# A change to a kernel

A Trainium2 kernel in raw Bass. Each change is traced through the code before it is run; then its result is given, and at the end why.

## The inputs

From the reference program:

~~~python
kernel_name = 'mk_xattn_ffn_d2_seqx_r8_f5d6c7'
~~~

The reference program's inputs, by name, type and shape:

~~~text
x: float32 [16, 100, 256]
ctx_512: float32 [16, 1444, 64]
L0_xattn_Wq: float32 [2048, 256]
L0_xattn_w_kc_q: float32 [16, 128, 192]
L0_xattn_w_kc_kv: float32 [16, 128, 64]
L0_xattn_W_qr: float32 [16, 192, 64]
L0_xattn_W_kr: float32 [16, 64, 64]
L0_xattn_Wo: float32 [256, 2048]
L0_ffn_router_w: float32 [8, 256]
L0_ffn_Wg: float32 [8, 688, 256]
L0_ffn_Wu: float32 [8, 688, 256]
L0_ffn_Wd: float32 [8, 256, 688]
L1_xattn_Wq: float32 [256, 256]
L1_xattn_Wkv_expand: float32 [512, 64]
L1_xattn_Wout: float32 [256, 256]
L1_ffn_gate_w: float32 [16, 256]
L1_ffn_w1: float32 [16, 256, 176]
L1_ffn_w2: float32 [16, 176, 256]
L1_ffn_sw1: float32 [1, 256, 176]
L1_ffn_sw2: float32 [1, 176, 256]
~~~

## The kernel

This version passes the check below. Parts that the changes do not touch are left out, as marked.

~~~python
from contextlib import ExitStack
import concourse.bass as bass
from concourse import mybir
ALU = mybir.AluOpType
ACT = mybir.ActivationFunctionType
F32 = mybir.dt.float32
F32R = mybir.dt.float32r
BF16 = mybir.dt.bfloat16
U32 = mybir.dt.uint32
AX = mybir.AxisListType
P = 128
B, S, D = 16, 100, 256
SK, DC = 1444, 64
H = 16
# ... lines 15 to 19 left out
HALF = DQ // 2
# ... lines 21 to 24 left out
E0, E1 = 8, 16
TOK = 256
TOK1 = P
# ... lines 28 to 34 stand in the diff
        self.banks = ctx.enter_context(nc.psum_tensor("banks", [P, 8, PSUM_COLS], F32))
        self.psum = [self.banks[:, i, :] for i in range(8)]
        self.stats = fixed(ctx, nc, "stats", [S, B, 6])
# ... lines 38 to 40 left out
    def sem(self, name):
        self.sems.append(self.nc.alloc_semaphore(name=name))
        return self.sems[-1]
# ... lines 44 to 47 left out
def fixed(ctx, nc, name, shape, dtype=F32):
    return ctx.enter_context(nc.sbuf_tensor(name, shape, dtype))
def as_f32(ap):
    return ap.bitcast(F32)
def layernorm(core, tag, X, XN, ident, XH, XL, known=0, loads=None, first=None):
    nc, psum = core.nc, core.psum
    with ExitStack() as ctx:
# ... lines 55 to 62 left out
        with nc.Block() as block:
            @block.sync
            def _(sp):
                if loads:
                    loads(sp)
            @block.vector
            def _(v):
# ... lines 70 to 86 left out
                nc.vector.scalar_tensor_tensor(var, diff, 0.25, sq, ALU.mult, ALU.add).then_inc(var_ready, 1)
# ... lines 88 to 94 left out
                for b in range(B):
                    nc.vector.tensor_scalar(XN[:, b, :], X[:, b, :], small[:, 0, b:b + 1], small[:, 3, b:b + 1],
                                            ALU.subtract, ALU.mult).then_inc(xn_ready, 1)
# ... lines 98 to 103 left out
            def _(act):
                act.wait_ge(var_ready, 1)
                nc.scalar.activation(small[:, 2, :], small[:, 1, :], ACT.Sqrt).then_inc(std_ready, 1)
                if first:
                    first[1](act)
                for n in range(NC * KD):
                    c, k = divmod(n, KD)
                    act.wait_ge(turned, n + 1)
                    nc.scalar.activation(XH[:, k, c * CH:(c + 1) * CH], psum[n][:, 0:CH], ACT.Copy).then_inc(hi_ready, 1)
            @block.tensor
            def _(pe):
                if first:
                    first[0](pe)
                for n in range(NC * KD):
                    c, k = divmod(n, KD)
                    pe.wait_ge(xn_ready, (c + 1) * CB)
                    for t in range(CB):
                        last = nc.tensor.transpose(psum[n][:, t * S:(t + 1) * S],
                                                   XN[:, c * CB + t, k * P:(k + 1) * P], ident[0:S, 0:S])
                    last.then_inc(turned, 1)
# ... lines 124 to 133 left out
        self.dram = dram
# ... lines 135 to 144 left out
        dram = self.dram
# ... lines 146 to 151 left out
def fold_weights(core, w, AH, AL, M2, BB):
# ... lines 153 to 160 left out
    with nc.Block() as block:
        @block.tensor
        def _(pe):
            pe.wait_ge(w.in_q, 32)
            for h in range(H):
                if h >= 2:
                    pe.wait_ge(a_lo, h - 1)
                for k in range(KD):
                    last = nc.tensor.matmul(psum[h % 2][:, k * DQ:(k + 1) * DQ], wq[:, h, k * P:(k + 1) * P],
                                            wkq[:, h, :], start=True, stop=True)
                last.then_inc(a_ready, 1)
            pe.wait_ge(w.in_r, 32)
            pe.wait_ge(w.in_o, 32)
            for h in range(H):
                if h >= 2:
                    pe.wait_ge(m_out, h - 1)
                    pe.wait_ge(b_out, h - 1)
                for half in range(2):
                    nc.tensor.matmul(psum[2 + h % 2][0:HALF, half * DC:(half + 1) * DC],
                                     wqr[:, h, half * HALF:(half + 1) * HALF], wkr[:, h, :], start=True, stop=True)
                nc.tensor.matmul(psum[4 + h % 2][0:DC, 0:D], wkv[:, h, :], wo[:, h, :],
                                 start=True, stop=True).then_inc(mb_ready, 1)
        @block.scalar
        def _(act):
            for h in range(H):
                act.wait_ge(a_ready, h + 1)
                nc.scalar.activation(AH[:, :, h, :], psum[h % 2][:, 0:KD * DQ].rearrange("p (k q) -> p k q", k=KD),
                                     ACT.Copy).then_inc(a_hi, 1)
            for h in range(H):
                act.wait_ge(mb_ready, h + 1)
                nc.scalar.activation(BB[(h % 2) * DC:(h % 2 + 1) * DC, h // 2, :], psum[4 + h % 2][0:DC, 0:D],
                                     ACT.Copy).then_inc(b_out, 1)
        @block.vector
        def _(v):
            for h in range(H):
                v.wait_ge(a_hi, h + 1)
                nc.vector.tensor_tensor(AL[:, :, h, :], psum[h % 2][:, 0:KD * DQ].rearrange("p (k q) -> p k q", k=KD),
                                        as_f32(AH[:, :, h, :]), ALU.subtract).then_inc(a_lo, 1)
            for h in range(H):
# ... lines 200 to 208 stand in the diff
        prod = fixed(ctx, nc, "rope_prod", [HALF, 2, 4, CH])
        rot = fixed(ctx, nc, "rotated", [HALF, TURNS, 2, CH])
        out_h = fixed(ctx, nc, "q_out_h", [P, SLOTS, CH], F32R)
        out_l = fixed(ctx, nc, "q_out_l", [P, SLOTS, CH], F32R)
        zeros = fixed(ctx, nc, "zeros", [P, 14, D])
        zeros_set = core.sem("lq_zeros")
        cleared = core.sem("lq_cleared")
# ... lines 216 to 223 left out
        sent = [core.sem(f"lq_sent{i}") for i in range(SLOTS)]
        with nc.Block() as block:
            @block.sync
# ... lines 227 to 234 stand in the diff
                    for j in range(HP):
                        sp.wait_ge(lo_done, c * HP + (BUFS + j + 1))
                        for row, part in enumerate((out_h, out_l)):
                            for o in range(2):
                                sp.dma_start(queries[c * CB:(c + 1) * CB].rearrange("b p h s -> p h b s")[row * DC:(row + 1) * DC, 2 * j + o],
                                             as_f32(part[o * DC:(o + 1) * DC, j % SLOTS, :]).rearrange("p (b s) -> p b s", b=CB)
# ... lines 241 to 247 stand in the diff
                    pe.wait_ge(rot_done, c * H + (BUFS + 2 * j + 2))
                    pe.wait_ge(lo_done, c * HP + (j + 1))
                    for half in range(2):
                        for o in range(2):
                            h = 2 * j + o
                            last = nc.tensor.matmul(psum[4 + j % 2][o * DC:(o + 1) * DC, 0:CH], M2[:, half, h, :],
# ... lines 254 to 256 left out
                for n in range(NC * H):
                    c, h = divmod(n, H)
                    pe.wait_ge(mul_done, n + 1)
                    for half in range(2):
                        last = split_products(nc, psum[2 * (h % 2) + half][0:HALF, 0:CH],
                                              [(AH[:, k, h, half * HALF:(half + 1) * HALF],
                                                AL[:, k, h, half * HALF:(half + 1) * HALF],
                                                XH[:, k, c * CH:(c + 1) * CH], XL[:, k, c * CH:(c + 1) * CH]) for k in range(KD)])
# ... lines 265 to 269 left out
            def _(v):
                v.memset(zeros[:], 0.0).then_inc(zeros_set, 1)
# ... lines 272 to 295 left out
            def _(pool):
                pool.sem_inc(rot_done, BUFS)
                for c in range(NC):
                    for h in range(H):
                        pool.wait_ge(mul_half, c * H + (h + 1))
                        if h % 2 == 0:
                            pool.wait_ge(qq_ready, c * HP + (h // 2 + 1))
                        for half in range(2):
                            if half:
                                pool.wait_ge(mul_done, c * H + (BUFS + h + 1))
                            last = nc.gpsimd.tensor_tensor(rot[:, h % TURNS, half, :], prod[:, h % 2, 2 * half, :],
                                                           prod[:, h % 2, 2 * half + 1, :], ALU.add)
                        last.then_inc(rot_done, 1)
            @block.scalar
            def _(act):
                for c in range(NC):
                    for j in range(HP):
                        act.wait_ge(qq_ready, c * HP + (TURNS // 2 + j + 1))
                        act.wait_ge(sent[j % SLOTS], c * (64 * HP // SLOTS) + (16 + 64 * (j // SLOTS)))
                        nc.scalar.activation(out_h[:, j % SLOTS, :], psum[4 + j % 2][:, 0:CH], ACT.Copy).then_inc(hi_done, 1)
def latent_attention(core, dram, X, ident, queries, recips, BB):
    nc, psum, banks = core.nc, core.psum, core.banks
    BUFS = 3
# ... lines 319 to 337 left out
    with ExitStack() as ctx:
# ... lines 339 to 348 left out
        R = fixed(ctx, nc, "R", [P, EB, 2, CH])
# ... lines 350 to 397 left out
        def query_loads(sp, b, r):
            sp.dma_start(as_f32(QS[r][:, 0:H * S]), queries[b].rearrange("p h s -> p (h s)")).then_inc(q_in[r], 16)
            sp.dma_start(as_f32(QB[r][DC:, 0:H * S]),
                         queries[b].rearrange("p h s -> p (h s)")[0:DC]).then_inc(q_in[r], 16)
# ... lines 402 to 418 left out
        def rotate_part(eng, ops, b, i):
# ... lines 420 to 425 left out
            if i < 4:
                row = i // 2
                ins = ops.tensor_tensor(raw[:, row, half], raw[:, row, half], ropeT[:, row, half], ALU.mult)
            elif i < 6:
                a, z = (i - 4) * DC // 2, (5 - i) * DC // 2
                ins = ops.tensor_tensor(prodk[:, :, a:a + DC // 2], rawk[:, :, z:z + DC // 2],
                                        ropek[:, 1, :, a:a + DC // 2], ALU.mult)
            elif i == 6:
                parts_done(6)
                ins = ops.tensor_tensor(rawk[:], rawk[:], ropek[:, 0], ALU.mult)
            elif i < 9:
                half = slice((i - 7) * KR, (i - 6) * KR)
                parts_done(4)
                ins = ops.tensor_tensor(raw[:, 0, half], raw[:, 0, half], raw[:, 1, half], ALU.add)
            elif i == 9:
                parts_done(7)
                ins = ops.tensor_tensor(KV[r][:], rawk[:], prodk[:], ALU.add)
            else:
# ... lines 444 to 446 left out
                ins = ops.tensor_tensor(KB[r][DC:, half], raw[DC:, 0, half], as_f32(KH[r][DC:, half]), ALU.subtract)
# ... lines 448 to 470 left out
        def turn_max(pe, b):
            pe.wait_ge(nm_ready, b_val(b) + 1)
            nc.tensor.transpose(psum[MISC][0:QT, 0:P], NM[:, :], ident[:, :]).then_inc(turned, 1)
# ... lines 474 to 481 left out
        def reduce_pair(v, b, i):
# ... lines 483 to 486 left out
            nc.vector.tensor_reduce(PM[:, 2 * i:2 * i + n], banks[:, k:k + n, 0:KW], AX.X, ALU.max).then_inc(red_done, 1)
# ... lines 488 to 493 left out
        def sum_even(v, b, n):
# ... lines 495 to 500 left out
            elif t < KT - 1:
                ins = nc.vector.tensor_tensor(acc, acc, tile_of(n, 0), ALU.add)
            else:
                if b is not FIRST:
                    v.wait_ge(sum_done, b_val(b) * 2 + (p - 1))
                ins = nc.vector.tensor_tensor(ES[:, p, 0, :], acc, tile_of(n, 0), ALU.add)
            ins.then_inc(even_sum, 1)
        def sum_odd(pool, b, n):
# ... lines 509 to 519 left out
            nc.gpsimd.tensor_tensor(out, first, tile_of(n, 1), ALU.add).then_inc(odd_sum, 1)
# ... lines 521 to 540 left out
        def divide(v, b):
# ... lines 542 to 544 left out
            nc.vector.tensor_tensor(CT[:].rearrange("p h s -> p (h s)"), CU[b_mod(b)][:].rearrange("p g c -> p (g c)"),
                                    RS[:].rearrange("p h s -> p (h s)"), ALU.mult).then_inc(ct_ready, 1)
# ... lines 547 to 551 left out
        def add_output(v, b):
            v.wait_ge(out_ready, b_val(b) + 2)
            x = X[:, b_val(b), :]
            nc.vector.tensor_tensor(x, psum[MISC][0:S, 0:D], x, ALU.add).then_inc(res_done, 1)
# ... lines 556 to 572 left out
        with nc.Block() as block:
            @block.sync
            def _(sp):
# ... lines 576 to 601 left out
            def _(pool):
                pool.wait_ge(consts, 32)
                pool.wait_ge(pads, BUFS)
                pool.wait_ge(k_ready, 1)
                for i in range(ROT - 1):
                    rotate_part(pool, nc.gpsimd, FIRST + 1, i)
                def step(b, has_next, has_keys):
                    for n in range(NS):
                        sum_odd(pool, b, n)
                        if n in ROT_AT and has_keys:
                            if n == ROT_AT[9]:
                                pool.wait_ge(av_done, b_val(b) * NS + EB)
                            rotate_part(pool, nc.gpsimd, b + 2, ROT_AT.index(n))
                steps(pool, step)
            @block.scalar
            def _(act):
# ... lines 618 to 655 left out
            def _(pe):
# ... lines 657 to 725 left out
            def _(v):
# ... lines 727 to 753 left out
                def step(b, has_next, has_keys):
                    for n in range(NS):
# ... lines 756 to 769 left out
                        if n == 2 * OUT_AT + 2 and b is not FIRST:
# ... lines 771 to 781 left out
class RouterInputs:
    NAMES = ("router", "iota", "steps", "below", "order", "tri")
    def __init__(self, core, ctx, dram, tag, E):
        nc = core.nc
        self.dram, self.tag = dram, tag
        self.router = fixed(ctx, nc, tag + "wr", [P, KD, E])
        self.iota = fixed(ctx, nc, tag + "iota", [S, E])
        self.steps = fixed(ctx, nc, tag + "steps", list(dram[tag + "steps"].shape))
        self.below = fixed(ctx, nc, tag + "below", [S, E, E])
        self.order = fixed(ctx, nc, tag + "order", list(dram[tag + "order"].shape))
        self.tri = fixed(ctx, nc, tag + "tri", [S, S])
        self.tiles_of = (self.router, self.iota, self.steps, self.below, self.order, self.tri)
# ... lines 794 to 797 left out
class Chain:
    def __init__(self, eng, sem):
        self.eng, self.sem, self.done = eng, sem, 0
    def apart(self, ins):
        self.done += 1
        ins.then_inc(self.sem, 1)
    def catch_up(self):
        self.eng.wait_ge(self.sem, self.done)
# ... lines 806 to 812 stand in the diff
    LISTED = inputs.order.shape[1]
    with ExitStack() as ctx:
        iota, below, tri = inputs.iota, inputs.below, inputs.tri
        steps = fixed(ctx, nc, tag + "tok_steps", [S, FULL])
# ... lines 817 to 822 stand in the diff
        sc = fixed(ctx, nc, tag + "sc", [S, B, E])
        top = fixed(ctx, nc, tag + "top", [S, B, 8])
        idx = fixed(ctx, nc, tag + "idx", [S, B, 8], U32)
        idf = fixed(ctx, nc, tag + "idf", [S, B, 8])
        one = fixed(ctx, nc, tag + "one", [S, B, E])
        two = fixed(ctx, nc, tag + "two", [S, B, E])
        both = fixed(ctx, nc, tag + "both", [S, B + 1, E], BF16)
        place = fixed(ctx, nc, tag + "place", [S, B, E])
        over = fixed(ctx, nc, tag + "over", [S, E, FULL])
        used = fixed(ctx, nc, tag + "used", [S, E])
        before = fixed(ctx, nc, tag + "before", [S, E, E])
# ... lines 834 to 845 left out
        chosen = core.sem(tag + "chosen")
        ranked = core.sem(tag + "ranked")
# ... lines 848 to 853 stand in the diff
                pe.wait_ge(parts, 1)
                for c in range(NC):
                    cols = slice(c * CH, (c + 1) * CH)
                    todo = [(w[:, k, :], x[:, k, cols]) for k in range(KD) for x in (XH, XL) for w in (WH, WL)]
                    for n, (lhs, rhs) in enumerate(todo):
                        last = nc.tensor.matmul(psum[2 + c][:, 0:CH], lhs, rhs, start=n == 0, stop=n == len(todo) - 1)
                    last.then_inc(flat_ready, 1)
                for b in range(B):
                    if b % CB == 0:
                        pe.wait_ge(flat_in, b // CB + 1)
                    last = nc.tensor.transpose(psum[0][0:S, b * E:(b + 1) * E], flat[:, b * S:(b + 1) * S], ident[0:E, 0:E])
                last.then_inc(scores, 1)
                pe.wait_ge(chosen, 1)
                nc.tensor.matmul(psum[1][0:S, 0:(B + 1) * E], trib[:], both[:].rearrange("p b e -> p (b e)"),
                                 start=True, stop=False)
                for b in range(B):
                    later = B - b
# ... lines 871 to 876 stand in the diff
                    act.wait_ge(flat_ready, c + 1)
                    nc.scalar.activation(flat[:, c * CH:(c + 1) * CH], psum[2 + c][0:E, 0:CH], ACT.Copy).then_inc(flat_in, 1)
                if grouped:
                    act.wait_ge(scores, 1)
                    nc.scalar.activation(sc[:].rearrange("p b e -> p (b e)"), psum[0][0:S, 0:B * E],
                                         ACT.Sigmoid).then_inc(given, 1)
                else:
                    act.wait_ge(asked, 1)
                    nc.scalar.activation(w[:, 1, :], w[:, 0, :], ACT.Exp).then_inc(given, 1)
            @block.vector
            def _(v):
# ... lines 888 to 891 left out
                v.wait_ge(inputs.loaded, 16 * len(inputs.NAMES))
                do(vec.tensor_copy(WH[:, :, 0:E], inputs.router[:]))
                vec.tensor_tensor(WL[:, :, 0:E], inputs.router[:], as_f32(WH[:, :, 0:E]), ALU.subtract).then_inc(parts, 1)
                vec.tensor_scalar(steps[:], inputs.order[:, 0:FULL], float(tok), None, ALU.mult)
# ... lines 896 to 901 stand in the diff
                do(vec.memset(both[:, B:, :], 0.0))
                if grouped:
# ... lines 904 to 906 left out
                    for n, (i, j) in enumerate(pairs):
                        do.apart(vec.tensor_tensor(sums[:, :, :, n], g[:, :, :, i], g[:, :, :, j], ALU.add))
                    do.catch_up()
                    do(vec.tensor_reduce(gs[:], sums[:], AX.X, ALU.max))
                    for i in range(G):
                        this = gs[:, :, i:i + 1]
                        if i:
                            do.apart(vec.tensor_tensor(ahead[:, :, i, 0:i], gs[:, :, 0:i], this.to_broadcast([S, B, i]), ALU.is_ge))
                        if i + 1 < G:
                            do.apart(vec.tensor_tensor(ahead[:, :, i, i + 1:], gs[:, :, i + 1:],
                                                       this.to_broadcast([S, B, G - 1 - i]), ALU.is_gt))
                    do.catch_up()
                    do(vec.tensor_reduce(rank[:], ahead[:], AX.X, ALU.add))
                    do(vec.tensor_scalar(rank[:], rank[:], 2.0, None, ALU.is_lt))
                    for i in range(G):
                        do.apart(vec.tensor_tensor(g[:, :, :, i], g[:, :, :, i], rank[:], ALU.mult))
# ... lines 923 to 926 left out
                for b in range(B):
                    do.apart(vec.max(top[:, b, :], sc[:, b, :]))
                do.catch_up()
                for b in range(B):
                    do.apart(vec.max_index(idx[:, b, :], top[:, b, :], sc[:, b, :]))
                do.catch_up()
                do(vec.tensor_copy(idf[:], idx[:]))
                for n, hot in enumerate((one, two)):
                    do.apart(vec.tensor_tensor(hot[:], iota[:].rearrange("p (o e) -> p o e", o=1).to_broadcast([S, B, E]),
                                         idf[:, :, n:n + 1].to_broadcast([S, B, E]), ALU.is_equal))
                do.catch_up()
                vec.tensor_tensor(both[:, 0:B, :], one[:], two[:], ALU.add).then_inc(chosen, 1)
# ... lines 939 to 974 left out
def experts(core, dram, tag, X, XN, ident, slots, w, tile_expert, rows_in, rows_out, E, NU, TR, NT, tiles, first_tile, BUFS,
            finish):
    nc, psum = core.nc, core.psum
    I = TR * NT
    HT = TOK // P
# ... lines 980 to 982 left out
    RING = 4
    LOOPS, REST = divmod(tiles - max(first_tile, 1), BUFS)
    assert REST >= 1 and max(first_tile - 1, 0) % BUFS == 0 and BUFS * NT % HB == 0 and YB + BUFS <= 8
    with ExitStack() as ctx:
# ... lines 987 to 992 left out
        xg = [fixed(ctx, nc, f"{tag}xg{u}", [P, HT, D]) for u in range(BUFS)]
        xh = [fixed(ctx, nc, f"{tag}xh{u}", [P, KD, TOK], F32R) for u in range(BUFS)]
        xl = [fixed(ctx, nc, f"{tag}xl{u}", [P, KD, TOK], F32R) for u in range(BUFS)]
        ys = [fixed(ctx, nc, f"{tag}ys{u}", [P, HT, D]) for u in range(BUFS)]
# ... lines 997 to 1000 left out
        back = fixed(ctx, nc, tag + "back", [S, RING, 2, D])
        shared = fixed(ctx, nc, tag + "shared", [S, B, D]) if first_tile else None
        scattered = core.sem(tag + "scattered")
        w_in = [core.sem(f"{tag}w_in{u}") for u in range(BUFS)]
        x_in = [core.sem(f"{tag}x_in{u}") for u in range(BUFS)]
# ... lines 1006 to 1017 left out
        y_done = core.sem(tag + "y")
        stored = [core.sem(f"{tag}stored{u}") for u in range(BUFS)]
        back_in = [core.sem(f"{tag}back{i}") for i in range(RING)]
# ... lines 1021 to 1023 left out
        def steps(eng, body):
# ... lines 1025 to 1029 left out
            base = max(first_tile, 1)
# ... lines 1031 to 1040 left out
        with nc.Block() as block:
            @block.sync
            def _(sp):
# ... lines 1044 to 1057 left out
                def load_rows(k, u):
                    sp.wait_ge(turned, k + 1)
                    sp.dma_start(xg[u][:], rows_in[bass.ts(k, TOK)].rearrange("(j p) d -> p j d", p=P)).then_inc(x_in[u], 16)
                def store(k, u):
                    sp.wait_ge(y_done, k + (BUFS + 1))
                    sp.dma_start(rows_out[bass.ts(k, TOK)].rearrange("(j p) d -> p j d", p=P), ys[u][:]).then_inc(stored[u], 16)
# ... lines 1064 to 1067 left out
                for k in range(HEAD):
                    if k >= BUFS:
                        load_weights(k, k % BUFS)
                    if k == first_tile:
                        sp.wait_ge(scattered, 16 * 2 * B)
# ... lines 1073 to 1086 left out
                if first_tile:
                    sp.dma_start(shared[:], rows_out[0:B * S].rearrange("(b s) d -> s b d", b=B)).then_inc(shared_in, 16)
# ... lines 1089 to 1092 left out
            def _(pool):
                def scatter(i):
                    n, b = divmod(i, B)
                    pool.indirect_dma_start(rows_in[:, :], bass.IndirectOffsetOnAxis(slots[:, n, b:b + 1], 0),
                                            XN[:, b, :], None).then_inc(scattered, 16)
                SHARE = -(-2 * B // max(first_tile - 3, 1))
                for k in range(first_tile):
                    for i in range(SHARE * k, min(SHARE * (k + 1), 2 * B)):
                        scatter(i)
                if not first_tile:
                    for i in range(2 * B):
                        scatter(i)
                for u, s in enumerate(stored):
                    pool.wait_ge(s, 16 * (1 + len(range(u, tiles, BUFS))))
                for b in range(B):
                    if b >= RING:
                        pool.wait_ge(added, b - RING + 1)
                    for n in range(2):
                        pool.indirect_dma_start(back[:, b % RING, n, :], None, rows_out[0:tiles * TOK, :],
                                                bass.IndirectOffsetOnAxis(slots[:, n, b:b + 1], 0)).then_inc(back_in[b % RING], 16)
            @block.tensor
            def _(pe):
                pe.sem_inc(down_done, BUFS * NT)
                pe.sem_inc(turned, BUFS)
                def turn(k, u, m):
                    pe.wait_ge(x_in[u], m * 16 + 16)
# ... lines 1119 to 1136 left out
                def down(k, u, t):
                    pe.wait_ge(hl_ready, k * NT + (HB + t + 1))
                    pe.wait_ge(dl_ready, k * NT + (BUFS * NT + t + 1))
                    if t == 0:
                        pe.wait_ge(y_done, k + 1)
# ... lines 1142 to 1163 left out
            def _(act):
# ... lines 1165 to 1217 left out
            def _(v):
# ... lines 1219 to 1222 left out
                v.sem_inc(y_done, BUFS)
# ... lines 1224 to 1228 left out
                def weights_low(k, u, part):
                    v.wait_ge(w_hi, k * (KD + 1) + (part + 1))
                    ins = nc.vector.tensor_tensor(UL[u][:, part], stage_u[u][:, part], as_f32(UH[u][:, part]), ALU.subtract)
# ... lines 1232 to 1237 left out
                def sums_out(k, u, m):
                    v.wait_ge(down_done, k * NT + (BUFS * NT + NT))
                    v.wait_ge(stored[u], m * 16 + 16)
                    nc.vector.tensor_copy(ys[u][:].rearrange("p j d -> p (j d)"), psum[YB + u][:, 0:HT * D]).then_inc(y_done, 1)
                def step(k, u, m):
                    def hidden(t):
# ... lines 1244 to 1246 left out
                        nc.vector.tensor_tensor(HF[:, b, :], psum[b][0:TR, TOK:2 * TOK], G[:, b, :], ALU.mult).then_inc(h_ready, 1)
# ... lines 1248 to 1281 left out
                if first_tile:
                    v.wait_ge(shared_in, 16)
                    nc.vector.tensor_tensor(X[:], X[:], shared[:], ALU.add).then_inc(first_in, 1)
                    v.wait_ge(first_in, 1)
                for b in range(B):
                    v.wait_ge(back_in[b % RING], 32 * (b // RING + 1))
                    for n in range(2):
                        ins = nc.vector.scalar_tensor_tensor(X[:, b, :], back[:, b % RING, n, :], w[:, 2 + n, b:b + 1],
                                                             X[:, b, :], ALU.mult, ALU.add)
# ... lines 1291 to 1296 left out
def gated_moe(core, dram, X, ident, rows_in, rows_out):
    nc = core.nc
    tag, tiles = "m0_", most_tiles(E0)
    with ExitStack() as ctx:
        XN = fixed(ctx, nc, tag + "XN", [S, B, D])
        slots = fixed(ctx, nc, tag + "slots", [S, 2, B], U32)
        w = fixed(ctx, nc, tag + "w", [S, 4, B])
        tile_expert = fixed(ctx, nc, tag + "tile_expert", [S, tiles], U32)
        with ExitStack() as stage:
            XH = fixed(stage, nc, tag + "XH", [P, KD, B * S], F32R)
            XL = fixed(stage, nc, tag + "XL", [P, KD, B * S], F32R)
            inputs = RouterInputs(core, stage, dram, tag, E0)
            layernorm(core, tag + "ln_", X, XN, ident, XH, XL, B - 1, inputs.load)
            route(core, inputs, tag, ident, XH, XL, E0, slots, w, tile_expert, tiles, TOK, False)
        experts(core, dram, tag, X, XN, ident, slots, w, tile_expert, rows_in, rows_out, E0, 2, 116, 6, tiles, 0, 2, None)
class GroupedWeights:
    I, TR, NT = 176, 88, 2
    def __init__(self, core, ctx, dram):
        nc = core.nc
        self.dram = dram
        self.up = fixed(ctx, nc, "m1_up", [P, E1 + 1, KD, self.I])
        self.down = fixed(ctx, nc, "m1_down", [self.TR, E1 + 1, self.NT, D])
        self.loaded = nc.alloc_semaphore(name="m1_weights")
    def load(self, sp):
        sp.dma_start(self.up[:].rearrange("p e k i -> p e (k i)"),
# ... lines 1322 to 1332 stand in the diff
        XH = fixed(ctx, nc, tag + "XH", [P, KD, B * S], F32R)
        XL = fixed(ctx, nc, tag + "XL", [P, KD, B * S], F32R)
# ... lines 1335 to 1343 stand in the diff
    UP, XB, HB, TB, YB = 0, 0, 2, 4, 6
    NU = NC * NT
    PAIRS = B // 2
    with ExitStack() as ctx:
# ... lines 1348 to 1354 stand in the diff
        ys = fixed(ctx, nc, "g_ys", [P, BUFS, D])
        back = fixed(ctx, nc, "g_back", [S, RING, 2, D])
        scattered = core.sem("g_scattered")
# ... lines 1358 to 1360 left out
        s_hid = core.sem("g_shid")
        s_down = core.sem("g_sdown")
# ... lines 1363 to 1368 stand in the diff
        hid_turned = core.sem("g_hidturned")
        ht_ready = core.sem("g_ht")
        down_done = core.sem("g_down")
        y_done = core.sem("g_y")
        stored = [core.sem(f"g_stored{u}") for u in range(BUFS)]
        back_in = [core.sem(f"g_back{b}") for b in range(B)]
# ... lines 1375 to 1377 left out
        with nc.Block() as block:
            @block.sync
            def _(sp):
# ... lines 1381 to 1416 stand in the diff
                pe.wait_ge(split_lo, KD)
                for n in range(NU):
# ... lines 1419 to 1422 left out
                    split_products(nc, psum[UP + n % 4][0:TR, 0:CH],
                                   [(SH[:, q, part], SL[:, q, part], XH[:, q, cols], XL[:, q, cols])
                                    for q in range(KD)]).then_inc(s_up, 1)
                for m in range(PAIRS):
# ... lines 1427 to 1429 left out
                    for j in range(2):
                        b = 2 * m + j
                        for t in range(NT):
                            last = nc.tensor.matmul(psum[YB + m % 2][0:S, j * D:(j + 1) * D], hidden[:, t, b * S:(b + 1) * S],
                                                    DW[:, E1, t, :], start=t == 0 and j == 0, stop=t == NT - 1 and j == 1)
                    last.then_inc(s_down, 1)
                def turn(k):
                    pe.wait_ge(x_in[k % BUFS], 16 * (k // BUFS + 1))
                    if k >= 2:
                        pe.wait_ge(xt_ready, k - 1)
                    for q in range(KD):
                        last = nc.tensor.transpose(psum[XB + k % 2][:, q * P:(q + 1) * P], xg[:, k % BUFS, q * P:(q + 1) * P],
                                                   ident[:, :])
                    last.then_inc(turned, 1)
                def expert_of(k):
                    return bass.ds(pe.value_load(tile_expert[0:1, k:k + 1], min_val=0, max_val=E1 - 1), 1)
# ... lines 1446 to 1461 left out
                def down(k, e):
                    pe.wait_ge(ht_ready, k + 1)
                    if k >= 2:
                        pe.wait_ge(y_done, k - 1)
# ... lines 1466 to 1483 left out
            def _(act):
                act.wait_ge(weights.loaded, 32)
                for q in range(KD):
                    nc.scalar.activation(SH[:, q], UW[:, E1, q], ACT.Copy).then_inc(split_hi, 1)
# ... lines 1488 to 1497 left out
                def hidden_out(k):
# ... lines 1499 to 1501 left out
                    nc.scalar.activation(ht[:, k % 2].rearrange("p t n -> p (t n)"), psum[TB + k % 2][0:TR, 0:NT * TOK1],
# ... lines 1503 to 1509 left out
            def _(v):
                for q in range(KD):
                    v.wait_ge(split_hi, q + 1)
                    nc.vector.tensor_tensor(SL[:, q], UW[:, E1, q], as_f32(SH[:, q]), ALU.subtract).then_inc(split_lo, 1)
                for m in range(PAIRS):
                    v.wait_ge(s_down, m + 1)
                    rows = X[:, 2 * m:2 * m + 2, :].rearrange("p b d -> p (b d)")
                    nc.vector.tensor_tensor(rows, rows, psum[YB + m % 2][0:S, 0:2 * D], ALU.add).then_inc(s_added, 1)
                def turned_out(k):
                    v.wait_ge(turned, k + 1)
# ... lines 1520 to 1530 stand in the diff
                        turned_out(k + 1)
                    if k >= 2:
# ... lines 1533 to 1539 stand in the diff
                        ins.then_inc(added if n else first_in, 1)
                        if not n:
                            v.wait_ge(first_in, b + 1)
def causal_attention(core, dram, X, ident, later):
    nc, psum = core.nc, core.psum
    HT = H // KD
    SCALE = HD ** -0.5
    with ExitStack() as ctx:
        XH = fixed(ctx, nc, "XH_c", [P, KD, B * S], F32R)
        XL = fixed(ctx, nc, "XL_c", [P, KD, B * S], F32R)
# ... lines 1550 to 1585 left out
        with ExitStack() as stage:
            XN = fixed(stage, nc, "XN_c", [S, B, D])
# ... lines 1588 to 1594 left out
        tiles = [("v", b, 0) for b in range(B)] + [("q", k, c) for c in range(NC) for k in range(KD)]
# ... lines 1596 to 1600 left out
        with nc.Block() as block:
            @block.tensor
            def _(pe):
                for n, (kind, k, c) in enumerate(tiles):
                    if n >= 8:
                        pe.wait_ge(moved_v if n % 2 else moved_a, (n - 8) // 2 + 1)
                    if n == B:
                        pe.wait_ge(parts, 1)
                    out = psum[n % 8]
                    cols = slice(c * CH, (c + 1) * CH)
                    if kind == "q":
                        last = split_products(nc, out[:, 0:CH], [(wqh[:, j, k * P:(k + 1) * P], wql[:, j, k * P:(k + 1) * P],
                                                                  XH[:, j, cols], XL[:, j, cols]) for j in range(KD)])
                    else:
                        last = nc.tensor.matmul(out[0:S, 0:D], lat[:, k * S:(k + 1) * S], wv[:], start=True, stop=True)
                    last.then_inc(proj, 1)
            @block.scalar
            def _(act):
                for n in range(0, len(tiles), 2):
                    act.wait_ge(proj, n + 1)
                    nc.scalar.activation(*place(n), ACT.Copy).then_inc(moved_a, 1)
            @block.vector
            def _(v):
                do = Chain(v, chain)
                v.wait_ge(loaded, 16 * 4)
                do(nc.vector.tensor_copy(wqh[:], wq[:]))
                nc.vector.tensor_tensor(wql[:], wq[:], as_f32(wqh[:]), ALU.subtract).then_inc(parts, 1)
                nc.vector.tensor_copy(maskb[:], mask[:])
                nc.vector.tensor_copy(identb[:], ident[0:S, 0:S])
                for n in range(1, len(tiles), 2):
                    v.wait_ge(proj, n + 1)
                    nc.vector.tensor_copy(*place(n)).then_inc(moved_v, 1)
# ... lines 1633 to 1670 left out
        with nc.Block() as block:
            @block.tensor
            def _(pe):
# ... lines 1674 to 1733 left out
            def _(act):
# ... lines 1735 to 1764 left out
            def _(v):
                def operands(i, u):
# ... lines 1767 to 1771 left out
                    nc.vector.tensor_copy(qb[u][:], QT[:, u, bass.ts(i, S)]).then_inc(ops_ready, 1)
                def maxima(i, u):
# ... lines 1774 to 1782 left out
                    nc.vector.tensor_scalar(nmax[u][:, 1, :], nmax[u][:, 0, :], -SCALE, None, ALU.mult).then_inc(neg_ready, 1)
# ... lines 1784 to 1789 left out
                def step(i, w):
# ... lines 1791 to 1807 left out
                    if has(i, 2, B + 1):
                        v.wait_ge(y_ready, i)
                        nc.vector.tensor_tensor(X[:, i - 2, :], psum[LB][0:S, 0:D], X[:, i - 2, :], ALU.add).then_inc(x_done, 1)
                    if has(i, 1, B):
# ... lines 1812 to 1819 left out
                        nc.vector.tensor_tensor(O[:].rearrange("p (h d) -> p h d", h=H),
                                                psum[OB][0:S, 0:D].rearrange("p (h d) -> p h d", h=H),
                                                rsum[:].rearrange("p (h o) -> p h o", o=1).to_broadcast([S, H, HD]),
                                                ALU.mult).then_inc(on_ready, 1)
                steps(v, step)
def model(nc, dram, out):
    with ExitStack() as ctx:
        core = Core(nc, ctx)
        X = fixed(ctx, nc, "X", [S, B, D])
        ident = fixed(ctx, nc, "ident", [P, P])
        loaded = core.sem("loaded")
        queries = nc.dram_tensor("queries", (B, P, H, S), F32).ap()
# ... lines 1832 to 1837 stand in the diff
                sp.dma_start(X[:], dram["x"].rearrange("b s d -> s b d")).then_inc(loaded, 16)
                sp.dma_start(ident[:], dram["ident"]).then_inc(loaded, 16)
                sp.wait_ge(loaded, 32)
        with ExitStack() as layer:
            BB = fixed(layer, nc, "BB", [P, H // 2, D])
            with ExitStack() as stage:
                XH = fixed(stage, nc, "XH_a", [P, KD, B * S], F32R)
                XL = fixed(stage, nc, "XL_a", [P, KD, B * S], F32R)
                AH = fixed(stage, nc, "AH", [P, KD, H, DQ], F32R)
                AL = fixed(stage, nc, "AL", [P, KD, H, DQ], F32R)
                M2 = fixed(stage, nc, "M2", [HALF, 2, H, DC])
                with ExitStack() as norm:
                    XN = fixed(norm, nc, "XN_a", [S, B, D])
# ... lines 1851 to 1863 stand in the diff
    f = np.arange(length, dtype=np.float32)[:, None] * inv.astype(np.float32)[None, :]
    return np.repeat(np.sin(f), 2, axis=-1), np.repeat(np.cos(f), 2, axis=-1)
def layouts(inputs):
    import numpy as np
    a = {k: np.asarray(v) for k, v in inputs.items()}
    T = np.ascontiguousarray
    out = {
# ... lines 1871 to 1877 left out
        "ident": np.eye(P, dtype=np.float32),
# ... lines 1879 to 1885 left out
    padded = np.zeros((B, SKP, DC), np.float32)
# ... lines 1887 to 1892 left out
    table = np.zeros((2, SKP, DC), np.float32)
    table[0, :SK], table[1, :SK] = cos, sin
    out["rope_k"] = T(table.reshape(2, KT, P, DC).transpose(2, 0, 1, 3))
    ones = np.zeros((P, KT, 2), np.float32)
# ... lines 1897 to 1905 left out
    E, I, NI, TR = 8, 688, 696, 116
# ... lines 1907 to 1922 left out
    E, I, TR = 16, 176, 88
# ... lines 1924 to 1935 left out
    out[tag + "order"] = every(np.arange(tiles))
    out[tag + "tri"] = np.triu(np.ones((S, S), np.float32), 1)
def kernel(**inputs):
# ... lines 1939 to 1943 left out
    arrays, dram = {}, {}
    for name, a in layouts(inputs).items():
        a = _np.ascontiguousarray(a)
        arrays[f"in_{name}"] = a
        dram[name] = nc.dram_tensor(f"in_{name}", a.shape, _mybir.dt.from_np(a.dtype), kind="ExternalInput").ap()
# ... lines 1949 to 1952 left out
~~~

## The check

Each version is built for the chip and then run in the instruction-level simulator with its race detector on. The run must end, and the outputs must be finite and agree with the reference within bounds. A version can fail by a data race, a semaphore race, a deadlock, NaN or inf, wrong values, a read of memory that it has not written, or a refusal by the build. The simulator fills memory that was never written with NaN and refuses most reads of bytes that still belong to an earlier tile.

## Change 1, to the kernel above

~~~diff
--- before.py
+++ after.py
@@ -28,7 +28,9 @@
 PSUM_COLS = 512
 def most_tiles(experts, tok=TOK):
     return (2 * B * S + experts * (tok - 1)) // tok
-ROWS = TOK * (-(-B * S // TOK) + most_tiles(E1))
+ROWS = TOK * most_tiles(E0)
+ROWS1 = TOK1 * most_tiles(E1, TOK1)
+DW1 = D + 1
 class Core:
     def __init__(self, nc, ctx):
         self.nc, self.ctx = nc, ctx
@@ -200,9 +202,10 @@
                 v.wait_ge(mb_ready, h + 1)
                 nc.vector.tensor_copy(M2[:, :, h, :],
                                       psum[2 + h % 2][0:HALF, 0:2 * DC].rearrange("p (a c) -> p a c", a=2)).then_inc(m_out, 1)
-def latent_queries(core, dram, XH, XL, AH, AL, M2, queries, rows_in):
+def latent_queries(core, dram, XH, XL, AH, AL, M2, queries, rows_in, tagged_rows):
     nc, psum = core.nc, core.psum
     SLOTS, BUFS, TURNS = 2, 2, 4
+    CLEAR = ROWS1 // P * DW1 // 4
     HP = H // 2
     with ExitStack() as ctx:
         rope = fixed(ctx, nc, "rope_q", [HALF, 4, S])
@@ -227,8 +230,11 @@
             def _(sp):
                 sp.dma_start(rope[:], dram["rope_q"]).then_inc(rope_in, 16)
                 sp.wait_ge(zeros_set, 1)
-                for r in range(0, ROWS // P, 14):
-                    sp.dma_start(rows_in[r * P:(r + 14) * P].rearrange("(p j) d -> p j d", p=P), zeros[:]).then_inc(cleared, 16)
+                for r in range(0, ROWS // P, 10):
+                    sp.dma_start(rows_in[r * P:(r + 10) * P].rearrange("(p j) d -> p j d", p=P), zeros[:, 0:10]).then_inc(cleared, 16)
+                tagged = tagged_rows.rearrange("(p j) d -> p (j d)", p=P)
+                for r in range(0, tagged.shape[1], CLEAR):
+                    sp.dma_start(tagged[:, r:r + CLEAR], zeros[:].rearrange("p j d -> p (j d)")[:, 0:CLEAR]).then_inc(cleared, 16)
                 for s in sent:
                     sp.sem_inc(s, 16)
                 for c in range(NC):
@@ -241,7 +247,7 @@
                                              ).then_inc(sent[j % SLOTS], 16)
                 for s in sent:
                     sp.wait_ge(s, 16 + 64 * NC * HP // SLOTS)
-                sp.wait_ge(cleared, 16 * (ROWS // P // 14))
+                sp.wait_ge(cleared, 16 * (ROWS // P // 10 + ROWS1 // P * DW1 // CLEAR))
             @block.tensor
             def _(pe):
                 def narrow(c, j):
@@ -806,7 +812,7 @@
     def __call__(self, ins):
         self.apart(ins)
         self.catch_up()
-def route(core, inputs, tag, ident, XH, XL, E, slots, w, tile_expert, tiles, tok, grouped):
+def route(core, inputs, tag, ident, XH, XL, E, slots, w, tile_expert, tiles, tok, grouped, tagged=None):
     nc, psum = core.nc, core.psum
     G = 4
     FULL = -(-B * S // tok)
@@ -817,6 +823,8 @@
         order = fixed(ctx, nc, tag + "tok_order", [S, tiles])
         WH = fixed(ctx, nc, tag + "wrh", [P, KD, P], F32R)
         WL = fixed(ctx, nc, tag + "wrl", [P, KD, P], F32R)
+        behind = fixed(ctx, nc, tag + "behind", [S, 1])
+        tokens = fixed(ctx, nc, tag + "tokens", [S, 2 * B])
         flat = fixed(ctx, nc, tag + "flat", [E, B * S])
         trib = fixed(ctx, nc, tag + "trib", [S, S], BF16)
         onesb = fixed(ctx, nc, tag + "onesb", [S, S], BF16)
@@ -848,6 +856,7 @@
         chain = core.sem(tag + "chain")
         asked = core.sem(tag + "asked")
         given = core.sem(tag + "given")
+        copied = core.sem(tag + "copied")
         with nc.Block() as block:
             @block.tensor
             def _(pe):
@@ -871,6 +880,12 @@
                     last = nc.tensor.matmul(psum[1][0:S, (b + 1) * E:(B + 1) * E], onesb[:],
                                             both[:, b:b + 1, :].to_broadcast([S, later, E]), start=False, stop=b == B - 1)
                 last.then_inc(ranked, 1)
+            @block.gpsimd
+            def _(pool):
+                if tagged is not None:
+                    for b in range(B):
+                        nc.gpsimd.tensor_copy(tagged[:, 1, b, 0:D], tagged[:, 0, b, 0:D]).then_inc(copied, 1)
+                    pool.wait_ge(copied, B)
             @block.scalar
             def _(act):
                 for c in range(NC):
@@ -896,6 +911,13 @@
                 vec.tensor_copy(order[:, 0:min(tiles, LISTED)], inputs.order[:, 0:min(tiles, LISTED)])
                 if tiles > LISTED:
                     vec.tensor_scalar(order[:, LISTED:], inputs.order[:, 0:tiles - LISTED], float(LISTED), None, ALU.add)
+                if tagged is not None:
+                    do(vec.tensor_reduce(behind[:], tri[:], AX.X, ALU.add))
+                    do(vec.tensor_scalar(behind[:], behind[:], -1.0, float(ROWS1 + S - 1), ALU.mult, ALU.add))
+                    do(vec.tensor_scalar(tokens[:], inputs.order[:, 0:2 * B], float(S), None, ALU.mult))
+                    for n in range(2):
+                        do.apart(vec.tensor_scalar(tagged[:, n, :, D:],
+                                                   tokens[:, n * B:(n + 1) * B].rearrange("p (b o) -> p b o", o=1), behind[:], None, ALU.add))
                 vec.tensor_copy(trib[:], tri[:])
                 vec.memset(onesb[:], 1.0)
                 vec.memset(ahead[:], 0.0)
@@ -1322,11 +1344,12 @@
                      self.dram["m1_up"].rearrange("e p k n i -> p e (k n i)")).then_inc(self.loaded, 16)
         sp.dma_start(self.down[:].rearrange("p e t d -> p e (t d)"),
                      self.dram["m1_down"].rearrange("e p t d -> p e (t d)")).then_inc(self.loaded, 16)
-def grouped_moe(core, dram, X, ident, rows_in, rows_out, weights, out):
+def grouped_moe(core, dram, X, ident, tagged_rows, results, weights, out):
     nc = core.nc
     tag, tiles = "m1_", most_tiles(E1, TOK1)
     with ExitStack() as ctx:
-        XN = fixed(ctx, nc, tag + "XN", [S, B, D])
+        tagged = fixed(ctx, nc, tag + "tagged", [S, 2, B, DW1])
+        XN = tagged[:, 0, :, 0:D]
         slots = fixed(ctx, nc, tag + "slots", [S, 2, B], U32)
         w = fixed(ctx, nc, tag + "w", [S, 4, B])
         tile_expert = fixed(ctx, nc, tag + "tile_expert", [S, tiles], U32)
@@ -1335,9 +1358,9 @@
         with ExitStack() as stage:
             inputs = RouterInputs(core, stage, dram, tag, E1)
             layernorm(core, tag + "ln_", X, XN, ident, XH, XL, B - 1, inputs.load)
-            route(core, inputs, tag, ident, XH, XL, E1, slots, w, tile_expert, tiles, TOK1, True)
-        grouped_experts(core, X, XN, XH, XL, ident, slots, w, tile_expert, rows_in, rows_out, weights, tiles, out)
-def grouped_experts(core, X, XN, XH, XL, ident, slots, w, tile_expert, rows_in, rows_out, weights, tiles, out):
+            route(core, inputs, tag, ident, XH, XL, E1, slots, w, tile_expert, tiles, TOK1, True, tagged)
+        grouped_experts(core, X, tagged, XH, XL, ident, slots, w, tile_expert, tagged_rows, results, weights, tiles, out)
+def grouped_experts(core, X, tagged, XH, XL, ident, slots, w, tile_expert, tagged_rows, results, weights, tiles, out):
     nc, psum, banks = core.nc, core.psum, core.banks
     UW, DW, I, TR, NT = weights.up, weights.down, weights.I, weights.TR, weights.NT
     BUFS, RING = 4, B
@@ -1348,7 +1371,9 @@
         SH = fixed(ctx, nc, "g_SH", [P, KD, I], F32R)
         SL = fixed(ctx, nc, "g_SL", [P, KD, I], F32R)
         hidden = fixed(ctx, nc, "g_hidden", [TR, NT, B * S])
-        xg = fixed(ctx, nc, "g_xg", [P, BUFS, D])
+        xg = fixed(ctx, nc, "g_xg", [P, BUFS, DW1])
+        token = fixed(ctx, nc, "g_token", [P, BUFS, 1], U32)
+        slot = fixed(ctx, nc, "g_slot", [P, tiles])
         xt = fixed(ctx, nc, "g_xt", [P, 2, KD, TOK1])
         hid = fixed(ctx, nc, "g_hid", [P, 2, I])
         ht = fixed(ctx, nc, "g_ht", [TR, 2, NT, TOK1])
@@ -1363,6 +1388,8 @@
         s_added = core.sem("g_sadded")
         x_in = [core.sem(f"g_xin{u}") for u in range(BUFS)]
         turned = core.sem("g_turned")
+        token_ready = core.sem("g_token")
+        numbered = core.sem("g_numbered")
         xt_ready = core.sem("g_xt")
         up_ready = core.sem("g_up")
         hid_ready = core.sem("g_hid")
@@ -1381,36 +1408,35 @@
                 def load(k):
                     if k >= BUFS:
                         sp.wait_ge(turned, k - BUFS + 1)
-                    sp.dma_start(xg[:, k % BUFS, :], rows_in[k * TOK1:(k + 1) * TOK1]).then_inc(x_in[k % BUFS], 16)
-                def store(k):
-                    sp.wait_ge(y_done, k + 1)
-                    sp.dma_start(rows_out[k * TOK1:(k + 1) * TOK1], ys[:, k % BUFS, :]).then_inc(stored[k % BUFS], 16)
+                        sp.wait_ge(token_ready, k - BUFS + 1)
+                    sp.dma_start(xg[:, k % BUFS, :], tagged_rows[k * TOK1:(k + 1) * TOK1]).then_inc(x_in[k % BUFS], 16)
                 sp.wait_ge(scattered, 16 * 2 * B)
                 for k in range(BUFS - 1):
                     load(k)
                 for k in range(tiles):
                     if k + BUFS - 1 < tiles:
                         load(k + BUFS - 1)
-                    if k >= 3:
-                        store(k - 3)
-                for k in range(tiles - 3, tiles):
-                    store(k)
+                for u in range(BUFS):
+                    sp.wait_ge(stored[u], 16 * len(range(u, tiles, BUFS)))
+                for b in range(B):
+                    sp.dma_start(back[:, b], results[ROWS1:].rearrange("(n b s) d -> b s n d", n=2, b=B)[b]).then_inc(back_in[b], 16)
                 for b in range(B):
                     sp.wait_ge(added, b + 1)
                     sp.dma_start(out[b], X[:, b, :]).then_inc(written, 16)
                 sp.wait_ge(written, 16 * B)
             @block.gpsimd
             def _(pool):
+                nc.gpsimd.iota(slot[:], [[P, tiles]], base=0, channel_multiplier=1,
+                               allow_small_or_imprecise_dtypes=True).then_inc(numbered, 1)
                 for b in range(B):
                     for n in range(2):
-                        pool.indirect_dma_start(rows_in[:, :], bass.IndirectOffsetOnAxis(slots[:, n, b:b + 1], 0),
-                                                XN[:, b, :], None).then_inc(scattered, 16)
-                for u in range(BUFS):
-                    pool.wait_ge(stored[u], 16 * len(range(u, tiles, BUFS)))
-                for b in range(B):
-                    for n in range(2):
-                        pool.indirect_dma_start(back[:, b, n, :], None, rows_out[0:tiles * TOK1, :],
-                                                bass.IndirectOffsetOnAxis(slots[:, n, b:b + 1], 0)).then_inc(back_in[b], 16)
+                        pool.indirect_dma_start(tagged_rows[:, :], bass.IndirectOffsetOnAxis(slots[:, n, b:b + 1], 0),
+                                                tagged[:, n, b, :], None).then_inc(scattered, 16)
+                for k in range(tiles):
+                    pool.wait_ge(y_done, k + 1)
+                    pool.wait_ge(token_ready, k + 1)
+                    pool.indirect_dma_start(results[:, :], bass.IndirectOffsetOnAxis(token[:, k % BUFS, :], 0),
+                                            ys[:, k % BUFS, :], None).then_inc(stored[k % BUFS], 16)
             @block.tensor
             def _(pe):
                 pe.wait_ge(weights.loaded, 32)
@@ -1520,11 +1546,15 @@
                     if k >= 2:
                         v.wait_ge(up_ready, k - 1)
                     nc.vector.tensor_copy(xt[:, k % 2].rearrange("p q n -> p (q n)"), psum[XB + k % 2][:, 0:KD * TOK1]).then_inc(xt_ready, 1)
+                    if k >= BUFS:
+                        v.wait_ge(stored[k % BUFS], 16 * (k // BUFS))
+                    nc.vector.tensor_tensor(token[:, k % BUFS, :], xg[:, k % BUFS, D:], slot[:, k:k + 1], ALU.max).then_inc(token_ready, 1)
                 def results_out(k):
                     v.wait_ge(down_done, k + 1)
                     if k >= BUFS:
                         v.wait_ge(stored[k % BUFS], 16 * (k // BUFS))
                     nc.vector.tensor_copy(ys[:, k % BUFS, :], psum[YB + k % 2][:, 0:D]).then_inc(y_done, 1)
+                v.wait_ge(numbered, 1)
                 turned_out(0)
                 for k in range(tiles + 2):
                     if k + 1 < tiles:
@@ -1533,7 +1563,7 @@
                         results_out(k - 2)
                 v.wait_ge(s_added, PAIRS)
                 for b in range(B):
-                    v.wait_ge(back_in[b], 32)
+                    v.wait_ge(back_in[b], 16)
                     for n in range(2):
                         ins = nc.vector.scalar_tensor_tensor(X[:, b, :], back[:, b, n, :], w[:, 2 + n, b:b + 1],
                                                              X[:, b, :], ALU.mult, ALU.add)
@@ -1832,6 +1862,8 @@
         recips = nc.dram_tensor("recips", (B, H, S), F32).ap()
         rows_in = nc.dram_tensor("rows_in", (ROWS, D), F32).ap()
         rows_out = nc.dram_tensor("rows_out", (ROWS, D), F32).ap()
+        tagged_rows = nc.dram_tensor("tagged_rows", (ROWS1, DW1), F32).ap()
+        results = nc.dram_tensor("results", (ROWS1 + 2 * B * S, D), F32).ap()
         with nc.Block() as block:
             @block.sync
             def _(sp):
@@ -1851,13 +1883,13 @@
                     weights = FoldInputs(core, norm, dram)
                     layernorm(core, "ln0_", X, XN, ident, XH, XL, 0, weights.load)
                     fold_weights(core, weights, AH, AL, M2, BB)
-                latent_queries(core, dram, XH, XL, AH, AL, M2, queries, rows_in)
+                latent_queries(core, dram, XH, XL, AH, AL, M2, queries, rows_in, tagged_rows)
             latent_attention(core, dram, X, ident, queries, recips, BB)
         core.release()
         gated_moe(core, dram, X, ident, rows_in, rows_out)
         grouped = GroupedWeights(core, ctx, dram)
         causal_attention(core, dram, X, ident, grouped.load)
-        grouped_moe(core, dram, X, ident, rows_in, rows_out, grouped, out)
+        grouped_moe(core, dram, X, ident, tagged_rows, results, grouped, out)
 def rope_tables(length, dim):
     import numpy as np
     inv = (np.float32(1.0) / np.power(np.float32(10000.0), np.arange(0, dim, 2, dtype=np.float32) / np.float32(dim)))
~~~

### Trace

**Step 1. The diff in order.**
- Constants: `ROWS` shrinks; `ROWS1` and `DW1` are new.
- `latent_queries`: clears `rows_in` in chunks of 10, clears `tagged_rows` too; the `cleared` total changes.
- `route`: new `behind`, `tokens`, semaphore `copied`, a Pool copy into `tagged[:, 1]`, and Vector writes of column `D:`.
- `grouped_moe`: `tagged` [S,2,B,257] replaces `XN`, which becomes a view.
- `grouped_experts`: `xg` is 257 wide; `token`, `slot`, `token_ready`, `numbered` are new.
- SP: `store` goes; loads wait on `token_ready`; `back` is read by plain DMA.
- Pool: an iota, wider scatters, and result scatters replacing the gathers.
- Vector: computes `token`; the `back_in` wait falls from 32 to 16.
- `model`: DRAM `tagged_rows` and `results`.

**Step 2. Do the clears cover their tensors?**
`most_tiles(E0)` = (3200+8·255)//256 = 20, so `ROWS` = 5120. `most_tiles(E1, TOK1)` = (3200+16·127)//128 = 40, so `ROWS1` = 5120.
For `rows_in`, r = 0, 10, 20, 30, the last ending at row 40·128 = 5120. The source `zeros[:, 0:10]` matches [128,10,256].
`CLEAR` = 40·257//4 = 2570. The view has 10280 columns, so r = 0, 2570, 5140, 7710 ends exactly. `zeros` holds 3584 columns per partition.
Eight DMAs give 128, and the wait is 16·(4+10280//2570) = 128. Only the full total is awaited, so partial increments mislead nobody.
The gated layer uses 20·256 = 5120 rows with `first_tile` 0, so the smaller `rows_in` and `rows_out` hold it.

**Step 3. Is the tag right?**
`tri` is `np.triu(..., 1)`, so row s sums to 99−s. `behind` = −(99−s)+5120+99 = 5120+s. `tokens` column n·16+b is 100(n·16+b). Tag = 5120+1600n+100b+s, at most 8319; `results` has 5120+3200 = 8320 rows.
The reader's `"(n b s) d -> b s n d"` inverts this, giving [100,2,256] for `back[:, b]`, and n matches `w[:, 2 + n]`.
The three dependent instructions use `do(...)`, which waits after each one. That wait is needed, since the Trainium skill's Vector page says the drain does not make a same-engine read-after-write safe. Both inputs follow the wait on `inputs.loaded`.

**Step 4. Is `inputs.order[:, 0:2 * B]` in range?**
It needs 32 listed columns. `LISTED` is `inputs.order.shape[1]`, from `every(np.arange(tiles))`; the line assigning that `tiles` for the grouped tag is left out. No printed line makes it shorter than 32, although the `tiles > LISTED` branch shows that 40 is not assumed. This remains a residual risk.

**Step 5. Are the writes to `tagged` ordered?**
Layernorm writes `tagged[:, 0, b, 0:256]` in an earlier block. Pool copies these columns into `tagged[:, 1]`; Vector writes only column 256 of both halves. The bytes are disjoint.
Pool ends with `wait_ge(copied, 16)`, matching sixteen increments. Vector's `do.apart` pair is included in the count of the following `do(vec.memset(both...))`. Both producers are therefore complete before their block ends, and the scatters are in a later block.
All 257 columns of both halves have a writer. Pool touches only SBUF here. The view `XN` has a row pitch of 1028 bytes, a multiple of four, and the printed layernorm uses index it in three dimensions.

**Step 6. Does space suffice?**
`tagged` costs 32896 bytes against 16384. Persistent printed tiles: X 16384, ident 512, stats 384, weights 58752, tagged 32896, slots/w/tile_expert 544, XH and XL 25600: 135072. Expert tiles: SH and SL 2816, hidden 12800, xg 4112, token and slot 176, xt 2048, hid 1408, ht 2048, ys 4096, back 32768: 62272. That makes 197344 of about 212992 bytes, some 15 KiB free. Unprinted additions to `Core` would have to be large to matter.

**Step 7. Token values and `xg` reuse.**
The iota gives slot[p,k] = 128k+p, exactly the row that `load(k)` puts on partition p. `numbered` is awaited before `turned_out(0)`.
A scattered row has a tag of at least 5120, above every slot number, so max keeps the tag. A padding row has the cleared 0, so max gives its own row below 5120. Destinations inside a DMA are unique, satisfying the DMA page's scatter rule. Values are small integers, exact in fp32, and written as U32.
Vector reads `xg` after `turned` ≥ k+1, which PE increments after its `x_in` wait: a transitive order from the load. At k=4, `load` waits for `turned` 1 and `token_ready` 1, so slot 0 has lost both readers. At k=39 it waits for 36 of both, covering tile 35.

**Step 8. Does the new `stored` wait close a cycle?**
`turned_out(4)` runs in Vector iteration 3 and waits for `stored[0]` ≥ 16, the store of tile 0. That needs y_done 1, from `results_out(0)` in iteration 2, and token_ready 1, long past. In general `turned_out(k+1)` needs the store of tile k−3, whose results were copied in iteration k−1. At the end, `turned_out(39)` in iteration 38 needs tile 35, copied in iteration 37. Vector never waits for its own later work, and `xt_ready` is issued before the new wait, so PE's wait for that tile's `xt_ready` is not held by it.
SP's load of tile k needs only token k−4, and the `stored` totals are 16·10 per slot, which Pool's ten scatters each reach. SP no longer blocks on `y_done`.

**Step 9. Could a `stored` wait be met by another increment?**
Pool issues the scatter of tile 4 only after y_done 5, and `results_out(4)` waits for `stored[0]` ≥ 16 beforehand. Thus one DMA per slot is in flight. Token slot 0 and ys slot 0 are overwritten only behind the same full count, meeting the DMA page's completion rule.

**Step 10. The final reads.**
SP waits for all four `stored` totals before reading `results[ROWS1:]`. Each of the 3200 tags sits in one unique slot, so every row there has been written. Each `back_in[b]` gets one DMA, hence 16. Padding rows below 5120 are never read. No PSUM access changed.

**Step 11. Weighing.**
No printed fault stands. The riskiest new access is the reuse of `token` under Pool's asynchronous scatter, closed by `v.wait_ge(stored[k % BUFS], 16 * (k // BUFS))`. The width of `inputs.order` and the builder's acceptance of the iota and the tag arithmetic leave some doubt. The forecast is a pass.

Verdict before the run: it passes the check (chance of passing: 79 in 100).

### Result

The version passed the check. It also gave the right result on a Trainium2 chip.

## Why change 1 passed

A near version failed with a data race:

~~~text
RaceCondition: Single-core race (core 0)
WRITE(results) without proper synchronization with prior op WRITE(results) that updates g_stored0 to 160, but this WRITE only waited on g_stored0 >= 144. Both are SDMA packets (numbered per (queue, engine) ring, over the whole run, in the order their producers registered them): prior is packets on SWDGE queue 0 (qPoolDynamic) engines 0,1,2,3,4,5,6,7,8,9,10,11,12,13,14,15 (#132 on engine 0); current is packets on SWDGE queue 0 (qPoolDynamic) engines 0,1,2,3,4,5,6,7,8,9,10,11,12,13,14,15 (#133 on engine 0): the two DMAs spray these bytes over their engines differently (or the simulator does not  [cut]
[cut]
~~~

From that version to this one (the hunks that bear on the fault; 2 others are left out):

~~~diff
--- before.py
+++ after.py
@@ -914,5 +914,5 @@
                 if tagged is not None:
                     do(vec.tensor_reduce(behind[:], tri[:], AX.X, ALU.add))
-                    do(vec.tensor_scalar(behind[:], behind[:], -1.0, float(S), ALU.mult, ALU.add))
+                    do(vec.tensor_scalar(behind[:], behind[:], -1.0, float(ROWS1 + S - 1), ALU.mult, ALU.add))
                     do(vec.tensor_scalar(tokens[:], inputs.order[:, 0:2 * B], float(S), None, ALU.mult))
                     for n in range(2):
@@ -1374,4 +1374,5 @@
         xg = fixed(ctx, nc, "g_xg", [P, BUFS, DW1])
         token = fixed(ctx, nc, "g_token", [P, BUFS, 1], U32)
+        slot = fixed(ctx, nc, "g_slot", [P, tiles])
         xt = fixed(ctx, nc, "g_xt", [P, 2, KD, TOK1])
         hid = fixed(ctx, nc, "g_hid", [P, 2, I])
@@ -1418,5 +1420,5 @@
                     sp.wait_ge(stored[u], 16 * len(range(u, tiles, BUFS)))
                 for b in range(B):
-                    sp.dma_start(back[:, b], results[1:].rearrange("(n b s) d -> b s n d", n=2, b=B)[b]).then_inc(back_in[b], 16)
+                    sp.dma_start(back[:, b], results[ROWS1:].rearrange("(n b s) d -> b s n d", n=2, b=B)[b]).then_inc(back_in[b], 16)
                 for b in range(B):
                     sp.wait_ge(added, b + 1)
@@ -1425,4 +1427,6 @@
             @block.gpsimd
             def _(pool):
+                nc.gpsimd.iota(slot[:], [[P, tiles]], base=0, channel_multiplier=1,
+                               allow_small_or_imprecise_dtypes=True).then_inc(numbered, 1)
                 for b in range(B):
                     for n in range(2):
@@ -1545,5 +1549,5 @@
                     if k >= BUFS:
                         v.wait_ge(stored[k % BUFS], 16 * (k // BUFS))
-                    nc.vector.tensor_copy(token[:, k % BUFS, :], xg[:, k % BUFS, D:]).then_inc(token_ready, 1)
+                    nc.vector.tensor_tensor(token[:, k % BUFS, :], xg[:, k % BUFS, D:], slot[:, k:k + 1], ALU.max).then_inc(token_ready, 1)
                 def results_out(k):
                     v.wait_ge(down_done, k + 1)
@@ -1859,5 +1864,5 @@
         rows_out = nc.dram_tensor("rows_out", (ROWS, D), F32).ap()
         tagged_rows = nc.dram_tensor("tagged_rows", (ROWS1, DW1), F32).ap()
-        results = nc.dram_tensor("results", (1 + 2 * B * S, D), F32).ap()
+        results = nc.dram_tensor("results", (ROWS1 + 2 * B * S, D), F32).ap()
         with nc.Block() as block:
             @block.sync
~~~

The easiest place to break was the result scatter, `pool.indirect_dma_start(results[:, :], bass.IndirectOffsetOnAxis(token[:, k % BUFS, :], 0), ...)`. Forty of these run, up to four in flight, and nothing orders the last four, those of tiles 36 to 39, against each other. Two scatters in flight together that write the same row of `results` are therefore unordered.

Tiles hold 40·128 = 5120 rows, but only 3200 carry a token; the other 1920 keep the cleared tag 0. In the near version `token` was a plain copy of that tag and `results` had one spare row (`1 + 2 * B * S`), so every padding row went to row 0. The message names two writes of `results`: the current one had waited for `g_stored0 >= 144` while the prior one brings it to 160. Row 0 as the shared address is likely, as the message prints none.

Here `ALU.max` with `slot[:, k:k + 1]` sends padding row p of tile k to row 128k+p, its own row below 5120, while real tags start at 5120 through `float(ROWS1 + S - 1)`. All destinations differ, within one DMA and between DMAs. The DMA page states that DMAs through the same engine are not ordered and that indices within one scatter must be unique; the case follows from those rules and the message.

The trace in hindsight. The forecast was right. Step 7 decided it: it derives separate destinations for tags and padding rows, though it claims uniqueness only "inside a DMA"; the same numbers give it across DMAs, which is what the near version lacked.

Step 9 is true in "Thus one DMA per slot is in flight": before the scatter of tile 4, Vector has seen `stored[0]` at 16. What it leaves out is that the four slots can overlap, for the last four tiles.

Step 4 left the width of `inputs.order` open, on left-out lines; the pass settles that 32 columns exist. Acceptance of the iota is settled too. The recounts agree: 20 and 40 tiles, `cleared` 128, highest tag 8319, space 135072 + 62272 = 197344 bytes.

To carry over. When indirect scatters replace plain stores and several are in flight, check that the rows they target are distinct across all of them, padding rows included; a per-slot semaphore does not order a scatter still in flight in another slot.
